# A change to a kernel

A Trainium2 kernel in raw Bass. Each change is traced through the code before it is run; then its result is given, and at the end why.

## The inputs

From the reference program:

~~~python
kernel_name = 'mk_gnn_preln_d4_gnn_r32_75fcd3'
~~~

The reference program's inputs, by name, type and shape:

~~~text
x: float32 [3125, 128]
src: int32 [100000]
dst: int32 [100000]
edge_type_16: int32 [100000]
edge_weight: float32 [100000]
L0_gnn_beta: float32 [1]
L0_gnn_eps: float32 [1]
L1_gnn_W1: float32 [128, 128]
L1_gnn_att_src1: float32 [4, 32]
L1_gnn_att_dst1: float32 [4, 32]
L1_gnn_b1: float32 [128]
L1_gnn_W2: float32 [128, 128]
L1_gnn_att_src2: float32 [4, 32]
L1_gnn_att_dst2: float32 [4, 32]
L1_gnn_b2: float32 [128]
L2_gnn_W: float32 [3, 128, 128]
L2_gnn_b: float32 [3, 128]
L2_gnn_gamma: float32 [3, 128]
L2_gnn_beta: float32 [3, 128]
L3_gnn_rel_weights: float32 [16, 128, 128]
L3_gnn_w_lin: float32 [128, 128]
L3_gnn_b_lin: float32 [128]
~~~

## The kernel

This version passes the check below. Parts that the changes do not touch are left out, as marked.

~~~python
from contextlib import ExitStack, contextmanager
import concourse.bass as bass
from concourse import mybir
FP32 = mybir.dt.float32
I32 = mybir.dt.int32
BF16 = mybir.dt.bfloat16
ALU = mybir.AluOpType
ACT = mybir.ActivationFunctionType
AX = mybir.AxisListType
P = 128
N_NODES, D = 3125, 128
N_EDGES = 100000
NT = -(-N_NODES // P)
NPAD = NT * P
LAST_ROWS = N_NODES - (NT - 1) * P
# ... lines 16 to 18 left out
CB = -(-NC_ // P)
# ... lines 20 to 29 left out
HEADS, HC = 4, 32
GROW3 = D + 4 * HEADS
N_RELS = 16
EPS = 1e-5
# ... lines 34 to 39 left out
SELECT = 20
# ... lines 41 to 44 left out
class Chain:
    def __init__(self, eng, sem, base=0):
        self.eng, self.sem, self.n, self.base = eng, sem, 0, base
    def __call__(self, ins):
        self.n += 1
        ins.then_inc(self.sem, 1)
        self.eng.wait_ge(self.sem, self.base + self.n)
# ... lines 52 to 60 left out
        def sb(name, shape, dt=FP32):
            return ctx.enter_context(nc.sbuf_tensor(f"{name}_{nc.next_id()}", shape, dt))
        def ps(name, shape, dt=FP32):
            return ctx.enter_context(nc.psum_tensor(f"{name}_{nc.next_id()}", shape, dt))
        def sem(name, for_pool_dma=False):
            s = nc.alloc_semaphore(f"{name}_{nc.next_id()}")
            if not for_pool_dma:
                sems.append(s)
            return s
        yield sb, ps, sem, (lambda: ctx.enter_context(nc.Block()))
def bc(ap, n):
    return ap.unsqueeze(len(ap.shape)).to_broadcast([*ap.shape, n])
def mid(ap, n):
    return ap.unsqueeze(1).to_broadcast([ap.shape[0], n, ap.shape[1]])
def at(i, n=1):
    return bass.ds(i, n)
def setup(nc, a, m):
    with phase(nc) as (sb, ps, sem, block_):
# ... lines 79 to 98 left out
        psum = ps("tp", [P, 2, 4, P])
        made, loaded, ends_in, cleared = sem("made"), sem("loaded"), sem("ends_in"), sem("cleared")
        keyed, spread = sem("keyed"), sem("spread")
# ... lines 102 to 105 left out
        stored, local, turned, taken, d_, b_in = sem("stored"), sem("local"), sem("turned"), sem("taken"), sem("d"), sem("b_in")
        block = block_()
# ... lines 108 to 110 left out
        def _(pool):
            kw = dict(allow_small_or_imprecise_dtypes=True)
# ... lines 113 to 132 left out
            for name, tile in (("src", raw[0]), ("dst", raw[1]), ("edge_type_16", raw[2]), ("edge_weight", w_raw)):
# ... lines 134 to 198 left out
        def _(pe):
            pe.wait_ge(local, 1)
            for b in range(CB):
                if b >= 2:
                    pe.wait_ge(taken, b - 1)
                for k in range(4):
                    last = nc.tensor.transpose(psum[:, b % 2, k, :], rec_pair[:, b, k * P:(k + 1) * P], m.ident[:, :])
                last.then_inc(turned, 1)
HEAD = 64
def cells(nc, m):
    with phase(nc) as (sb, ps, sem, block_):
# ... lines 210 to 212 left out
        ones, ones_b = sb("ones", [P, P]), sb("ones_b", [P, 1], BF16)
        of_tile = sb("of_tile", [P, CB, NT], BF16)
        tile_of = sb("tile_of", [P, NPP])
        before = sb("before", [P, CB * (CB + 1) // 2, P], BF16)
# ... lines 217 to 221 left out
        end, end_i = sb("end", [NT, NT]), sb("end_i", [NT, NT], I32)
        spread_base = sb("spread_base", [NT, NT, NT])
        first = sb("first", [P, CB, NT])
        row = [r.rearrange("p t f -> p (t f)")[0:1, 0:P * NT] for r in (m.acc[:, :, :], m.acc2[:, :, :])]
# ... lines 226 to 237 left out
        total, var, sq = sb("total", [P, NT]), sb("var", [P, NT]), sb("sq", [P, 2, D])
        centred, measured, bent = sem("centred"), sem("measured"), sem("bent")
        placed, var_ready, root, n2, root2, scattered = sem("placed"), sem("var_ready"), sem("root"), sem("n2"), sem("root2"), sem("scattered", True)
        empty = sb("empty", [P, NCH * 3 // 4])[:, :]
        psum = ps("rank", [P, 8, 512])
        tiles_in, numbered, split, totalled, counted, sized, summed, based, spread, offs, taken, ranked, select, d_ = (
# ... lines 244 to 250 left out
        block = block_()
        groups = [range(j, min(j + SELECT, P * b + P)) for b in range(CB) for j in range(P * b, P * b + P, SELECT)]
        per_block = -(-P // SELECT)
        @block.gpsimd
        def _(pool):
            nc.gpsimd.iota(kcol[:, :], [[P, KB]], 0, 1, allow_small_or_imprecise_dtypes=True)
            nc.gpsimd.iota(nowhere[:, :], [[0, CB], [P, P]], NOWHERE, 1, allow_small_or_imprecise_dtypes=True).then_inc(numbered, 1)
            nc.gpsimd.memset(empty, 1000.0).then_inc(filled, 1)
            pool.wait_ge(filled, 1)
            nc.gpsimd.memset(empty.rearrange("p (k c) -> p k c", c=3)[:, :, 2], 0.0).then_inc(blank, 1)
            pool.wait_ge(blanked, 64)
            pool.wait_ge(placed, 1)
            for j in range(HEAD):
                pool.indirect_dma_start(m.cells_dram[:, :], bass.IndirectOffsetOnAxis(ap=m.place[:, j:j + 1], axis=0), m.rec[:, j, :], None).then_inc(scattered, 16)
            pool.wait_ge(scattered, 16 * HEAD)
# ... lines 266 to 419 left out
        def _(pe):
# ... lines 421 to 438 left out
            flat = spread_base[:, :, :].rearrange("p a b -> p (a b)")
# ... lines 440 to 455 left out
    for gi, js in enumerate(SORTED):
# ... lines 457 to 465 left out
def source_tops(nc, m):
    RANGES = [(0, (KB - 1) * P), ((KB - 1) * P, NCH)]
    with phase(nc) as (sb, ps, sem, block_):
# ... lines 469 to 471 left out
        ev, rest, back = sb("ev", [P, P]), sb("rest", [P, P]), sb("back", [P, P])
# ... lines 473 to 481 left out
        psum = ps("alike", [P, 3, 8, P])
        tp = ps("tp", [P, 2, 512])
        moved = [sem(f"moved{g}", True) for g in range(R)]
        landed, made, tables_in, until_ready, until_out, until_in, rows_in0, rows_in1, prepped, stored, coded, code_turned = (
            sem(n) for n in ("landed", "made", "tables_in", "until_ready", "until_out", "until_in", "rows_in0", "rows_in1", "prepped", "stored", "coded", "code_turned"))
        rows_in, part_in = [rows_in0, rows_in1], [sem("part_in0"), sem("part_in1")]
        tiles_in, turned, copied, laid, peaked, seg_ready, seg_turned, seg_laid, spread, d_ = (
            sem(n) for n in ("tiles_in", "turned", "copied", "laid", "peaked", "seg_ready", "seg_turned", "seg_laid", "spread", "d"))
        block = block_()
        per_part = PART // 8
        @block.gpsimd
        def _(pool):
            nc.gpsimd.iota(shifts[:, :, :], [[1, BITS], [0, P]], 0, 0).then_inc(made, 1)
            sort_edges(nc, m, pool, moved, landed)
# ... lines 496 to 529 left out
        def _(dve):
# ... lines 531 to 585 left out
            flat = psum[:, :, :, :].rearrange("p r u e -> p (r u e)")
            split3(dve, step, v, flat[:, 0:NCH], [m.top_parts[:, :, k] for k in range(3)], all_rest[:, :], all_back[:, :])
        @block.scalar
        def _(act):
            for b in range(KB):
                act.wait_ge(turned, b + 1)
                cols = slice(b * P, (b + 1) * P)
                nc.scalar.activation(m.ends_col[:, :, cols], tp[:, b % 2, 0:2 * P].rearrange("p (c e) -> p c e", c=2), ACT.Copy)
                nc.scalar.activation(m.w_col[:, cols], tp[:, b % 2, 2 * P:3 * P], ACT.Copy).then_inc(copied, 1)
        @block.tensor
        def _(pe):
# ... lines 597 to 620 left out
            flat = psum[:, :, :, :].rearrange("p r u e -> p (r u e)")
# ... lines 622 to 625 left out
def edge_shares(nc, m):
    n_parts = NCH // PART
    with phase(nc) as (sb, ps, sem, block_):
# ... lines 629 to 631 left out
        psum = ps("tops", [P, 4, 512])
        row_in = [sem(f"row_in{k}") for k in range(3)]
        laid, told, summed, lowered, shared = (sem(n) for n in ("laid", "told", "summed", "lowered", "shared"))
        block = block_()
        @block.sync
        def _(sp):
            for q in range(n_parts):
                if q >= 3:
                    sp.wait_ge(laid, 4 * (q - 2))
                sp.dma_start(lo_row[q % 3][:, :], m.lo_dram[q * PART * P:(q + 1) * PART * P].rearrange("(o k) -> o k", o=1)
                             .to_broadcast([P, PART * P])).then_inc(row_in[q % 3], 16)
# ... lines 643 to 666 left out
        def _(act):
            for q in range(n_parts):
                act.wait_ge(lowered, q + 1)
                nc.scalar.activation(m.share_col[:, q * PART:(q + 1) * PART], gap[:, q % 2, :], ACT.Exp).then_inc(shared, 1)
        @block.tensor
        def _(pe):
            for q in range(n_parts):
                if q >= 4:
                    pe.wait_ge(summed, q - 3)
                for u in range(PART):
                    if u % 8 == 0:
                        pe.wait_ge(laid, 4 * q + u // 8 + 1)
                    last = nc.tensor.matmul(psum[:, q % 4, 3 * u:3 * u + 3], hot[q % 2][:, u * P:(u + 1) * P], m.top_parts[:, q * PART + u, :],
                                            start=True, stop=True)
                last.then_inc(told, 1)
TURNS = NCH // BB
RING = 3
STAGES = 4
HALVES = [range(c, min(c + 2, NCELLS)) for c in range(0, NCELLS, 2)]
def dense(nc, m):
    WIDTH = PLANES * P
    with phase(nc) as (sb, ps, sem, block_):
# ... lines 689 to 691 left out
        zeros_b, zeroed = sb("zeros_b", [P, 512], BF16), sem("zeroed")
        total = ps("total", [P, 8 * 512])
        spots = total[:, :].rearrange("p (s n) -> p s n", n=512)
        cleared, marked, summed, evicted, freed = (sem(n) for n in ("cleared", "marked", "summed", "evicted", "freed"))
        stored = [sem(f"stored{k}") for k in range(STAGES)]
        block = block_()
        @block.sync
        def _(sp):
            for i, cs in enumerate(HALVES):
                sp.wait_ge(evicted, i + 1)
                for c in cs:
                    d, t = c // NT, c % NT
                    sp.dma_start(m.ac_dram[t][:, :, d * P:(d + 1) * P], stage[:, i % STAGES, c % 2, :, :]).then_inc(stored[i % STAGES], 16)
            for k in range(STAGES):
                sp.wait_ge(stored[k], 16 * sum(len(cs) for cs in HALVES[k::STAGES]))
        @block.scalar
        def _(act):
# ... lines 709 to 711 left out
            end = end_of(0)
            for i, cs in enumerate(HALVES):
# ... lines 714 to 723 left out
                if i + 1 < len(HALVES) - 1:
                    end = end_of(i + 1)
# ... lines 726 to 733 left out
        def _(dve):
            v = nc.vector
            def mark(n):
# ... lines 737 to 739 left out
                v.tensor_tensor(to[:, b, :, 1, :], mid(m.iota[:, :], BB), bc(m.ends_col[:, 1, cols], P), ALU.is_equal).then_inc(marked, 1)
                v.tensor_tensor(from_[:, b, :, :], mid(m.iota[:, :], BB), bc(m.ends_col[:, 0, cols], P), ALU.is_equal).then_inc(marked, 1)
                dve.wait_ge(marked, 4 * n + 1)
                v.tensor_tensor(to[:, b, :, 0, :], to[:, b, :, 1, :], bc(m.w_col[:, cols], P), ALU.mult).then_inc(marked, 1)
                v.tensor_tensor(to[:, b, :, 2, :], to[:, b, :, 1, :], bc(m.share_col[:, cols], P), ALU.mult).then_inc(marked, 1)
            v.memset(fresh[:, :, :, :], 0.0).then_inc(cleared, 1)
            v.memset(zeros_b[:, :], 0.0).then_inc(cleared, 1)
            dve.wait_ge(cleared, 2)
            v.tensor_copy(fresh[:, 2, 1, :], m.ident[:, :])
            dve.wait_ge(zeroed, 1)
            v.tensor_copy(total[:, P:2 * P], m.ident[:, :]).then_inc(cleared, 1)
            v.sem_inc(freed, SPOTS)
            dve.wait_ge(cleared, 3)
# ... lines 753 to 755 left out
        def _(pe):
# ... lines 757 to 760 left out
            pe.wait_ge(cleared, 2)
# ... lines 762 to 764 left out
            pe.wait_ge(cleared, 3)
            word = word_of(0)
            need = need_of(word)
            for k in range(NCH // G):
# ... lines 769 to 773 left out
                for c in range(G):
                    u = (k * G + c) % BB
                    spot = pe.snap((word >> (3 * c)) & (SPOTS - 1), min_val=0, max_val=SPOTS - 1)
                    nc.tensor.matmul(spots[:, at(spot), 0:WIDTH].rearrange("p o n -> p (o n)"), from_[:, n % RING, u, :],
                                     to[:, n % RING, u, :, :].rearrange("p k d -> p (k d)"), start=False, stop=False, skip_group_check=True).then_inc(summed, 1)
# ... lines 779 to 785 left out
def l0_sum(nc, m):
    with phase(nc) as (sb, ps, sem, block_):
# ... lines 788 to 790 left out
        total = ps("total", [P, 8 * 512])
        strip_in = [sem(f"strip_in{k}") for k in range(L0_STRIPS)]
        d_, row_ready, used, closed, taken, flipped, based = (sem(n) for n in ("d", "row_ready", "used", "closed", "taken", "flipped", "based"))
        block = block_()
        blocks = [slice(k * 512, min(k * 512 + 512, NPAD)) for k in range(7)]
        groups = [range(t, min(t + 4, NT)) for t in range(0, NT, 4)]
        @block.sync
        def _(sp):
            for t in range(NT):
                if t >= L0_STRIPS:
                    sp.wait_ge(used, t - L0_STRIPS + 1)
                sp.dma_start(strip[:, t % L0_STRIPS, :], m.ac_dram[t][:, 2, :]).then_inc(strip_in[t % L0_STRIPS], 16)
        @block.vector
        def _(dve):
            v = nc.vector
            step = Chain(dve, d_)
            for t in range(NT):
                one = slice(t, t + 1)
                dve.wait_ge(strip_in[t % L0_STRIPS], 16 * (t // L0_STRIPS + 1))
                step(v.tensor_reduce(den[:, one], strip[:, t % L0_STRIPS, :], AX.X, ALU.add))
                step(v.scalar_tensor_tensor(den[:, one], den[:, one], 0.5, m.norm[:, one], ALU.max, ALU.mult))
                step(v.reciprocal(per_den[:, one], den[:, one]))
# ... lines 813 to 815 left out
            for g, tiles in enumerate(groups):
                dve.wait_ge(flipped, g + 1)
                cols = slice(g * 512, g * 512 + len(tiles) * P)
                into = m.x[:, tiles[0]:tiles[0] + len(tiles), :]
                step(v.tensor_tensor(into, into, total[:, cols].rearrange("p (t f) -> p t f", f=D), ALU.add))
        @block.scalar
        def _(act):
            for k, cols in enumerate(blocks):
                act.wait_ge(closed, k + 1)
                nc.scalar.activation(sums[:, cols], total[:, cols], ACT.Copy).then_inc(taken, 1)
        @block.tensor
        def _(pe):
            for t in range(NT):
                pe.wait_ge(row_ready, t + 1)
                for cols in blocks:
                    last = nc.tensor.matmul(total[:, cols], rows[:, t, :], strip[:, t % L0_STRIPS, cols], start=t == 0, stop=t == NT - 1)
                    if t == NT - 1:
                        last.then_inc(closed, 1)
                if t < NT - 1:
                    last.then_inc(used, 1)
            for g, tiles in enumerate(groups):
                pe.wait_ge(taken, g + 1)
# ... lines 838 to 881 stand in the diff
            for q, js in enumerate(groups):
                if q >= AHEAD:
                    pool.wait_ge(summed, q - AHEAD + 1)
# ... lines 885 to 911 stand in the diff
                pe.wait_ge(hot, gi + 1)
                for k, j in enumerate(js):
# ... lines 914 to 922 stand in the diff
        step(v.tensor_copy(part, rest))
# ... lines 924 to 972 stand in the diff
PIECE = HALF // 4
FLOOR = 3e38
def gat_layer(nc, m, weight, att_src, att_dst, bias, first):
    blocks = [slice(k * 512, min(k * 512 + 512, NPAD)) for k in range(7)]
    acc, acc2, h = (r.rearrange("p t f -> p (t f)") for r in (m.acc[:, :, :], m.acc2[:, :, :], m.h[:, :, :]))
    with phase(nc) as (sb0, ps0, sem0, block0):
        hw = sb0("hw", [P, NT, HEADS, 2 * HC])
        a_src, a_dst, b_row = sb0("a_src", [P, 2, NT, HEADS]), sb0("a_dst", [P, NT, HEADS]), sb0("b_row", [P, D])
        top = sb0("top", [P, NT, HEADS])
        att_rep = sb0("att_rep", [P, 3, HEADS, P])
        hwT = sb0("hwT", [P, NPAD])
        with phase(nc) as (sb, ps, sem, block_):
            w, att = sb("w", [P, D]), sb("att", [P, 2])
            low, high, att_h = sb("low", [P, HEADS]), sb("high", [P, HEADS]), sb("att_h", [P, 2, HEADS])
            psum = ps("proj", [P, 8, 512])
            w_in, att_in, d_, ready, done, taken, scored, noted, projected, laid = (
                sem(n) for n in ("w_in", "att_in", "d", "ready", "done", "taken", "scored", "noted", "projected", "laid"))
            block = block_()
            @block.sync
            def _(sp):
                sp.dma_start(w[:, :], weight).then_inc(w_in, 16)
                with nc.allow_non_contiguous_dma(reason="a number a partition"):
                    for k, v in enumerate((att_src, att_dst)):
                        sp.dma_start(att[:, k:k + 1], v.rearrange("h c -> (h c)").unsqueeze(1)).then_inc(att_in, 16)
                    sp.dma_start(b_row[:, :], row_of(bias)).then_inc(att_in, 16)
            @block.vector
            def _(dve):
                v = nc.vector
                step = Chain(dve, d_)
# ... lines 1002 to 1011 left out
                v.nop().then_inc(ready, 1)
                for t in range(NT):
                    dve.wait_ge(projected, t + 1)
                    v.tensor_copy(hw[:, t, :, 0:HC], psum[:, 2 + t % 4, 0:D].rearrange("p (h c) -> p h c", h=HEADS)).then_inc(laid, 1)
# ... lines 1016 to 1020 left out
            def _(act):
                for k, cols in enumerate(blocks):
                    act.wait_ge(done, k + 1)
                    nc.scalar.activation(hwT[:, cols], psum[:, k % 2, 0:cols.stop - cols.start], ACT.Copy).then_inc(taken, 1)
            @block.tensor
            def _(pe):
                pe.wait_ge(w_in, 16)
                for k, cols in enumerate(blocks):
                    if k >= 2:
                        pe.wait_ge(taken, k - 1)
                    nc.tensor.matmul(psum[:, k % 2, 0:cols.stop - cols.start], w[:, :], m.hT[:, cols], start=True, stop=True).then_inc(done, 1)
                for t in range(NT):
                    if t >= 4:
                        pe.wait_ge(laid, t - 3)
                    nc.tensor.matmul(psum[:, 2 + t % 4, 0:D], m.hT[:, t * P:(t + 1) * P], w[:, :], start=True, stop=True).then_inc(projected, 1)
                pe.wait_ge(taken, len(blocks))
                pe.wait_ge(ready, 1)
# ... lines 1038 to 1041 left out
        with phase(nc) as (sb, ps, sem, block_):
            row = sb("row", [P, HEADS, NPAD])
# ... lines 1044 to 1046 left out
            ones = sb("ones", [P, 1])
# ... lines 1048 to 1051 left out
            spread, taken, topped, masked = sem("spread"), sem("taken"), sem("topped"), sem("masked")
            mask_in, col_in, out = ([sem(f"{n}{k}") for k in range(2)] for n in ("mask_in", "col_in", "out"))
            ready, marked, turned, counted = (sem(n) for n in ("ready", "marked", "turned", "counted"))
            d_ = sem("d")
# ... lines 1056 to 1059 left out
            kind, into = (1, m.cnt) if first else (0, m.deg)
# ... lines 1061 to 1156 left out
BLOCKS = -(-HALF // P)
def gat_sums(nc, m, hw, a_src, b_row, top, att_rep, hwT):
# ... lines 1159 to 1161 left out
    acc, acc2, h_ = (r.rearrange("p t f -> p (t f)") for r in (m.acc[:, :, :], m.acc2[:, :, :], m.h[:, :, :]))
    with phase(nc) as (sb, ps, sem, block_):
        steep, flat = sb("steep", [P, 2, 2, HALF]), sb("flat", [P, 2, 2, HALF])
        count = sb("count", [P, 2, HALF])
        minus, diag = sb("minus", [P, P]), sb("diag", [P, BLOCKS, P])
        shared = sb("shared", [P, BLOCKS, P])
        both = shared[:, :, :].rearrange("p b n -> p (b n)")
# ... lines 1169 to 1174 left out
        psum = ps("sums", [P, 8, 512])
        peaked, exped, weighed, used = (sem(n) for n in ("peaked", "exped", "weighed", "used"))
        diag_made, lifted, laid = (sem(n) for n in ("diag_made", "lifted", "laid"))
        kept, across, shared_out, scaled, biased, split, curved, back, put = (
            sem(n) for n in ("kept", "across", "shared_out", "scaled", "biased", "split", "curved", "back", "put"))
        count_in = [sem(f"count_in{k}") for k in range(2)]
        block = block_()
# ... lines 1182 to 1193 left out
        def _(sp):
            for n in range(len(parts) * NT):
                h = parts[n // NT][0]
                if n >= 2:
                    sp.wait_ge(weighed, 2 * (n - 1))
                sp.dma_start(count[:, n % 2, :], m.ac_dram[n % NT][:, 1, h * HALF:(h + 1) * HALF]).then_inc(count_in[n % 2], 16)
        @block.scalar
        def _(act):
            def lay(j, r):
# ... lines 1203 to 1206 left out
                for q in (2 * pair, 2 * pair + 1):
                    into = (flat, steep)[kind][:, j % 2, kk, pieces[q]]
# ... lines 1209 to 1250 left out
        def _(dve):
            v = nc.vector
            def turn(j, kk):
                h, g = parts[j]
                tiles = slice(h * HALF // P, h * HALF // P + BLOCKS)
# ... lines 1256 to 1268 left out
            def scale(i):
                dve.wait_ge(shared_out, i + 1)
                v.tensor_tensor(by_block(y), across_view(i)[:, :, :, 0:HC], bc(share[:, :, :], HC), ALU.mult).then_inc(scaled, 1)
            def shift(i):
# ... lines 1273 to 1275 left out
                v.tensor_tensor(y2, y2, mid(b_row[:, g * 2 * HC:(g + 1) * 2 * HC], BLOCKS), ALU.add).then_inc(biased, 1)
# ... lines 1277 to 1315 left out
        def _(pe):
            def lift(j, r):
# ... lines 1318 to 1320 left out
                if r >= 2:
                    pe.wait_ge(laid, 16 * j + 2 * (r - 1))
# ... lines 1323 to 1331 left out
                last.then_inc(lifted, 1)
            def cross(i, bs):
                pe.wait_ge(kept, 4 * (i + 1))
                for b in bs:
                    w = min(P, HALF - b * P)
                    last = nc.tensor.transpose(psum[0:w, banks(i) + b // 4, b % 4 * P:(b % 4 + 1) * P], saved[:, b * P:b * P + w], m.ident[:, :])
                if bs[-1] == BLOCKS - 1:
                    last.then_inc(across, 1)
            def go_back(i, bs):
                pe.wait_ge(curved, i + 1)
                for b in bs:
                    w = min(P, HALF - b * P)
                    last = nc.tensor.transpose(psum[0:2 * HC, banks(i) + b // 4, b % 4 * P:b % 4 * P + w], y[0:w, b * 2 * HC:(b + 1) * 2 * HC], m.ident[0:w, 0:w])
                if bs[-1] == BLOCKS - 1:
                    last.then_inc(back, 1)
            for r in range(8):
                lift(0, r)
            for n in range(last_unit):
# ... lines 1350 to 1352 left out
                for q, piece in enumerate(pieces):
# ... lines 1354 to 1361 left out
                        cross(i - 1, range(9, BLOCKS))
                    if u == 17:
                        go_back(i - 1, range(0, 5))
                    if u == 18:
                        go_back(i - 1, range(5, 9))
                    if u == 19:
                        go_back(i - 1, range(9, BLOCKS))
                if i + 1 < len(parts) and 24 <= u < 40 and u % 2 == 0:
                    lift(i + 1, (u - 24) // 2)
# ... lines 1371 to 1418 stand in the diff
        w, xl = sb("w", [P, D]), sb("xl", [P, NT, D])
        strip = sb("strip", [P, STRIPS, NPAD])
        par = sb("par", [P, 3])
        pieces = [(s, min(s + 512, N_NODES)) for s in range(0, N_NODES, 512)]
        stats, mv = sb("stats", [P, len(pieces), 6]), sb("mv", [P, 2])
        scale, shift = sb("scale", [P, 1]), sb("shift", [P, 1])
        total = ps("total", [P, 8 * 512])
        w_in, p_in, done, taken, used, d_, var_ready, root = (
            sem(n) for n in ("w_in", "p_in", "done", "taken", "used", "d", "var_ready", "root"))
        strip_in = [sem(f"strip_in{k}") for k in range(STRIPS)]
        block = block_()
        blocks = [slice(k * 512, min(k * 512 + 512, N_NODES)) for k in range(7)]
        hT, lastT = m.hT[:, 0:N_NODES], m.lastT[:, 0:N_NODES]
        @block.sync
        def _(sp):
            sp.dma_start(w[:, :], weight).then_inc(w_in, 16)
            with nc.allow_non_contiguous_dma(reason="a number a partition"):
                for k, v in enumerate((b, gamma, beta)):
                    sp.dma_start(par[:, k:k + 1], v.unsqueeze(1)).then_inc(p_in, 16)
            for t in range(NT):
                if t >= STRIPS:
                    sp.wait_ge(used, t - STRIPS + 1)
                sp.dma_start(strip[:, t % STRIPS, :], m.ac_dram[t][:, 0, :]).then_inc(strip_in[t % STRIPS], 16)
        @block.tensor
        def _(pe):
            pe.wait_ge(w_in, 16)
            for t in range(NT):
                if t >= 4:
                    pe.wait_ge(taken, t - 3)
                nc.tensor.matmul(total[:, t % 4 * 512:t % 4 * 512 + D], m.hT[:, t * P:(t + 1) * P], w[:, :], start=True, stop=True).then_inc(done, 1)
            pe.wait_ge(taken, NT)
            for t in range(NT):
                pe.wait_ge(strip_in[t % STRIPS], 16 * (t // STRIPS + 1))
                into = strip[:, t % STRIPS, :]
                for cols in blocks:
                    last = nc.tensor.matmul(total[:, cols], xl[:, t, :], into[:, cols], start=t == 0, stop=t == NT - 1)
                last.then_inc(used, 1)
        @block.scalar
        def _(act):
            for t in range(NT):
                act.wait_ge(done, t + 1)
                nc.scalar.activation(xl[:, t, :], total[:, t % 4 * 512:t % 4 * 512 + D], ACT.Copy, scale=m.dinv[:, t:t + 1]).then_inc(taken, 1)
            act.wait_ge(var_ready, 1)
            nc.scalar.activation(scale[:, :], scale[:, :], ACT.Sqrt).then_inc(root, 1)
        @block.vector
        def _(dve):
# ... lines 1465 to 1476 left out
            v.tensor_scalar(scale[:, :], mv[:, 1:2], EPS, None, ALU.add).then_inc(var_ready, 1)
            dve.wait_ge(root, 1)
            step(v.reciprocal(scale[:, :], scale[:, :]))
            step(v.tensor_tensor(scale[:, :], scale[:, :], par[:, 1:2], ALU.mult))
            step(v.tensor_scalar(hT, lastT, mv[:, 0:1], scale[:, 0:1], ALU.subtract, ALU.mult))
            step(v.tensor_scalar(hT, hT, par[:, 2:3], 0.0, ALU.add, ALU.max))
def rgcn_table(nc, m, rel_weights):
    with phase(nc) as (sb, ps, sem, block_):
        w = sb("w", [P, N_RELS, D])
        rows = sb("rows", [P, 2, N_RELS, D])
        psum = ps("rel", [P, 2, 4, 512])
        w_in, done, taken = sem("w_in"), sem("done"), sem("taken")
        out = [sem("out0"), sem("out1")]
        block = block_()
        table = m.rel_dram.rearrange("(r t p) f -> t p r f", r=N_RELS, p=P)
        @block.sync
        def _(sp):
            sp.dma_start(w[:, :, :], rel_weights.rearrange("r i h -> i r h")).then_inc(w_in, 16)
            for t in range(NT):
                sp.wait_ge(taken, 4 * (t + 1))
                sp.dma_start(table[t], rows[:, t % 2, :, :]).then_inc(out[t % 2], 16)
            for k in range(2):
                sp.wait_ge(out[k], 16 * ((NT + 1 - k) // 2))
        @block.tensor
        def _(pe):
            pe.wait_ge(w_in, 16)
            for t in range(NT):
                for g in range(4):
                    if t >= 2:
                        pe.wait_ge(taken, 4 * (t - 2) + g + 1)
                    nc.tensor.matmul(psum[:, t % 2, g, :], m.hT[:, t * P:(t + 1) * P],
                                     w[:, 4 * g:4 * g + 4, :].rearrange("p r f -> p (r f)"), start=True, stop=True).then_inc(done, 1)
        @block.scalar
        def _(act):
            for t in range(NT):
                if t >= 2:
                    act.wait_ge(out[t % 2], 16 * (t // 2))
                for g in range(4):
# ... lines 1515 to 1546 stand in the diff
    m = Memory()
    with ExitStack() as ctx:
        def sb(name, shape, dt=FP32):
            return ctx.enter_context(nc.sbuf_tensor(name, shape, dt))
        m.iota, m.ident = sb("iota", [P, P]), sb("ident", [P, P])
        m.pcol = sb("pcol", [P, 1])
        m.beta, m.eps1 = sb("beta", [P, 1]), sb("eps1", [P, 1])
        m.x, m.h = sb("x", [P, NT, D]), sb("h", [P, NT, D])
        m.acc, m.acc2 = sb("acc", [P, NT, D]), sb("acc2", [P, NT, GROW3])
        m.dinv, m.cnt_inv, m.deg, m.cnt = (sb(n, [P, NT]) for n in ("dinv", "cnt_inv", "deg", "cnt"))
# ... lines 1557 to 1563 left out
        m.rel_dram = dram("rel_dram", [N_RELS * NPAD, D])
        m.first_dram, m.cell_dram = dram("first_dram", [NPP, NT]), dram("cell_dram", [4, NCH])
        m.cells_dram, m.ends_dram = dram("cells_dram", [P * NCH + P * P, 3]), dram("ends_dram", [NCELLS], I32)
        m.ac_dram = dram("ac_dram", [NT, P, PLANES, NPAD])
        m.mask_dram = dram("mask_dram", [NT, P, NPAD], BF16)
        m.tile_dram = dram("tile_dram", [NPP], I32)
        with ExitStack() as tables:
# ... lines 1571 to 1573 left out
            early_acc, early_acc2 = (r.rearrange("p t f -> p (t f)")[:, 0:2 * NCH].rearrange("p (k c) -> p k c", k=2) for r in (m.acc[:, :, :], m.acc2[:, :, :]))
# ... lines 1575 to 1580 left out
                setup(nc, a, m)
                m.rec, m.place = sb0("rec", [P, NPAIRS_PAD, 3]), sb0("place", [P, NPAIRS_PAD], I32)
                cells(nc, m)
                source_tops(nc, m)
            edge_shares(nc, m)
            dense(nc, m)
            l0_sum(nc, m)
        m.hT = sb("hT", [P, NPAD])
        if stop > 1:
# ... lines 1590 to 1618 stand in the diff
def kernel(**inputs):
    import numpy as _np
    import concourse.bacc as _bacc
    from concourse import mybir as _mybir
    from concourse.bass_utils import run_bass_kernel_spmd as _run
    nc = _bacc.Bacc("TRN2", target_bir_lowering=False, num_devices=1)
    arrays, args = {}, {}
    for name in _INS:
        v = _np.ascontiguousarray(inputs[name])
# ... lines 1628 to 1633 left out
~~~

## The check

Each version is built for the chip and then run in the instruction-level simulator with its race detector on. The run must end, and the outputs must be finite and agree with the reference within bounds. A version can fail by a data race, a semaphore race, a deadlock, NaN or inf, wrong values, a read of memory that it has not written, or a refusal by the build. The simulator fills memory that was never written with NaN and refuses most reads of bytes that still belong to an earlier tile.

## Change 1, to the kernel above

~~~diff
--- before.py
+++ after.py
@@ -838,44 +838,113 @@
                 for k, t in enumerate(tiles):
                     last = nc.tensor.transpose(total[:, g * 512 + k * P:g * 512 + (k + 1) * P], sums[:, t * P:(t + 1) * P], m.ident[:, :])
                 last.then_inc(flipped, 1)
-def layernorm_relu(nc, m, out):
+def norm_turn(nc, m, add, along):
+    groups = [range(t, min(t + 4, NT)) for t in range(0, NT, 4)]
+    columns = [slice(b * 512, min(b * 512 + 512, NPAD)) for b in range(7)]
     with phase(nc) as (sb, ps, sem, block_):
-        total, var = sb("total", [P, NT]), sb("var", [P, NT])
-        sq = sb("sq", [P, NT, D])
-        d_, var_ready, root = sem("d"), sem("var_ready"), sem("root")
+        stats, mv, rstd = sb("stats", [P, NT, 6]), sb("mv", [P, NT, 2]), sb("rstd", [P, NT])
+        came, went = ps("came", [P, 2, 4, P]), ps("went", [P, 2, 4, P])
+        back, added, measured, told, var_ready, root, normed, flipped, taken, d_ = (
+            sem(n) for n in ("back", "added", "measured", "told", "var_ready", "root", "normed", "flipped", "taken", "d"))
+        if along:
+            diag, ones = sb("diag", [P, NT, P]), sb("ones", [P, P])
+            pos, safe = sb("pos", [P, NT]), sb("safe", [P, NT])
+            row = ps("row", [P, 2, 512])
+            lifted, degree_root, spread, laid, row_taken = (sem(n) for n in ("lifted", "degree_root", "spread", "laid", "row_taken"))
         block = block_()
+        hT = m.hT[:, :].rearrange("p (t n) -> p t n", t=NT)
+        @block.tensor
+        def _(pe):
+            if add:
+                for g, tiles in enumerate(groups):
+                    if g >= 2:
+                        pe.wait_ge(added, g - 1)
+                    for k, t in enumerate(tiles):
+                        last = nc.tensor.transpose(came[:, g % 2, k, :], hT[:, t, :], m.ident[:, :])
+                    last.then_inc(back, 1)
+            if along:
+                pe.wait_ge(spread, 1)
+                flat = diag[:, :, :].rearrange("p t d -> p (t d)")
+                for b, cols in enumerate(columns):
+                    if b >= 2:
+                        pe.wait_ge(row_taken, b - 1)
+                    nc.tensor.matmul(row[:, b % 2, 0:cols.stop - cols.start], ones[:, :], flat[:, cols], start=True, stop=True).then_inc(laid, 1)
+            for g, tiles in enumerate(groups):
+                pe.wait_ge(normed, tiles[-1] + 1)
+                if g >= 2:
+                    pe.wait_ge(taken, g - 1)
+                for k, t in enumerate(tiles):
+                    last = nc.tensor.transpose(went[:, g % 2, k, :], m.h[:, t, :], m.ident[:, :])
+                last.then_inc(flipped, 1)
+        @block.scalar
+        def _(act):
+            if along:
+                act.wait_ge(lifted, 1)
+                nc.scalar.activation(safe[:, :], safe[:, :], ACT.Sqrt).then_inc(degree_root, 1)
+            act.wait_ge(var_ready, 1)
+            nc.scalar.activation(rstd[:, :], rstd[:, :], ACT.Sqrt).then_inc(root, 1)
+            if along:
+                for b, cols in enumerate(columns):
+                    act.wait_ge(laid, b + 1)
+                    nc.scalar.activation(m.dinv_row[:, cols], row[:, b % 2, 0:cols.stop - cols.start], ACT.Copy).then_inc(row_taken, 1)
+            for g, tiles in enumerate(groups):
+                act.wait_ge(flipped, g + 1)
+                n = len(tiles)
+                nc.scalar.activation(hT[:, tiles[0]:tiles[0] + n, :], went[:, g % 2, 0:n, :], ACT.Relu).then_inc(taken, 1)
         @block.vector
         def _(dve):
             v = nc.vector
             step = Chain(dve, d_)
-            step(v.tensor_reduce(total[:, :], m.x[:, :, :], AX.X, ALU.add))
-            step(v.tensor_scalar(total[:, :], total[:, :], 1.0 / D, None, ALU.mult))
-            step(v.tensor_tensor(out[:, :, 0:D], m.x[:, :, :], bc(total[:, :], D), ALU.subtract))
-            step(v.tensor_tensor(sq[:, :, :], out[:, :, 0:D], out[:, :, 0:D], ALU.mult))
-            step(v.tensor_reduce(var[:, :], sq[:, :, :], AX.X, ALU.add))
-            v.tensor_scalar(var[:, :], var[:, :], 1.0 / D, EPS, ALU.mult, ALU.add).then_inc(var_ready, 1)
+            if along:
+                v.memset(ones[:, :], 1.0)
+                step(v.tensor_scalar(m.cnt_inv[:, :], m.cnt[:, :], 1.0, None, ALU.max))
+                step(v.reciprocal(m.cnt_inv[:, :], m.cnt_inv[:, :]))
+                step(v.tensor_scalar(pos[:, :], m.deg[:, :], 0.0, None, ALU.is_gt))
+                step(v.tensor_tensor(safe[:, :], m.deg[:, :], pos[:, :], ALU.mult))
+                step(v.tensor_tensor(safe[:, :], safe[:, :], pos[:, :], ALU.subtract))
+                v.tensor_scalar(safe[:, :], safe[:, :], 1.0, None, ALU.add).then_inc(lifted, 1)
+            for g, tiles in enumerate(groups):
+                if add:
+                    n = len(tiles)
+                    into = m.x[:, tiles[0]:tiles[0] + n, :]
+                    dve.wait_ge(back, g + 1)
+                    v.tensor_tensor(into, into, came[:, g % 2, 0:n, :], ALU.add).then_inc(added, 1)
+                    dve.wait_ge(added, g + 1)
+                for t in tiles:
+                    v.bn_stats(stats[:, t, :], m.x[:, t, :]).then_inc(measured, 1)
+            dve.wait_ge(measured, NT)
+            for t in range(NT):
+                v.bn_aggr(mv[:, t, :], stats[:, t, :]).then_inc(told, 1)
+            dve.wait_ge(told, NT)
+            v.tensor_scalar(rstd[:, :], mv[:, :, 1], EPS, None, ALU.add).then_inc(var_ready, 1)
+            if along:
+                dve.wait_ge(degree_root, 1)
+                step(v.reciprocal(safe[:, :], safe[:, :]))
+                step(v.tensor_tensor(m.dinv[:, :], safe[:, :], pos[:, :], ALU.mult))
+                v.tensor_tensor(diag[:, :, :], mid(m.ident[:, :], NT), bc(m.dinv[:, :], P), ALU.mult).then_inc(spread, 1)
             dve.wait_ge(root, 1)
-            step(v.reciprocal(var[:, :], var[:, :]))
-            step(v.tensor_tensor(out[:, :, 0:D], out[:, :, 0:D], bc(var[:, :], D), ALU.mult))
-            step(v.tensor_scalar(out[:, :, 0:D], out[:, :, 0:D], 0.0, None, ALU.max))
-        @block.scalar
-        def _(act):
-            act.wait_ge(var_ready, 1)
-            nc.scalar.activation(var[:, :], var[:, :], ACT.Sqrt).then_inc(root, 1)
+            step(v.reciprocal(rstd[:, :], rstd[:, :]))
+            for t in range(NT):
+                v.tensor_scalar(m.h[:, t, :], m.x[:, t, :], mv[:, t, 0:1], rstd[:, t:t + 1], ALU.subtract, ALU.mult).then_inc(normed, 1)
 def tile_times(pe, word, k, scale):
     down = P.bit_length() - scale.bit_length()
     return pe.snap((word >> (5 * k + down)) & (31 * scale), min_val=0, max_val=31 * scale)
 AHEAD = 16
 SLOTS = AHEAD * G
-def relation_sum(nc, m):
+def relation_sum(nc, m, weight, b_lin, out_dram):
     groups = [range(j, min(j + G, NPAIRS)) for j in range(0, NPAIRS, G)]
+    quads = [range(t, min(t + 4, NT)) for t in range(0, NT, 4)]
     with phase(nc) as (sb, ps, sem, block_):
         ring = sb("ring", [P, SLOTS, D])
         onehot = sb("onehot", [P, U, P])
-        zeros = sb("zeros", [P, 512])
+        zeros_b = sb("zeros_b", [P, 512], BF16)
+        w, b_row = sb("w", [P, D]), sb("b_row", [P, D])
         total = ps("total", [P, 8 * 512])
+        proj = total[:, 7 * 512:].rearrange("p (k f) -> p k f", f=D)
         fetched = [sem(f"fetched{k}", True) for k in range(AHEAD)]
         cleared, hot, summed, closed, d_ = (sem(n) for n in ("cleared", "hot", "summed", "closed", "d"))
+        w_in, projected, proj_out, ready, tanhed, final, stored = (
+            sem(n) for n in ("w_in", "projected", "proj_out", "ready", "tanhed", "final", "stored"))
         block = block_()
         @block.gpsimd
         def _(pool):
@@ -885,27 +954,67 @@
                 for j in js:
                     pool.indirect_dma_start(ring[:, j % SLOTS, :], None, m.rel_dram[:, :],
                                             bass.IndirectOffsetOnAxis(ap=m.rel_pair[:, j:j + 1], axis=0)).then_inc(fetched[q % AHEAD], 16)
+        @block.sync
+        def _(sp):
+            sp.dma_start(w[:, :], weight).then_inc(w_in, 16)
+            sp.dma_start(b_row[:, :], row_of(b_lin)).then_inc(w_in, 16)
+            for b, tiles in enumerate(quads):
+                sp.wait_ge(final, b + 1)
+                if tiles[-1] < NT - 1:
+                    sp.dma_start(out_dram[tiles[0] * P:(tiles[-1] + 1) * P, :].rearrange("(t p) f -> p t f", p=P),
+                                 m.x[:, tiles[0]:tiles[-1] + 1, :]).then_inc(stored, 16)
+                else:
+                    sp.dma_start(out_dram[(NT - 1) * P:, :], m.x[0:LAST_ROWS, NT - 1, :]).then_inc(stored, 16)
+            sp.wait_ge(stored, 16 * len(quads))
+        @block.scalar
+        def _(act):
+            for t in range(NT):
+                act.wait_ge(projected, t + 1)
+                nc.scalar.activation(m.acc2[:, t, 0:D], proj[:, t % 4, :], ACT.Copy).then_inc(proj_out, 1)
+            for b, tiles in enumerate(quads):
+                act.wait_ge(ready, b + 1)
+                some = m.acc[:, tiles[0]:tiles[-1] + 1, 0:D]
+                nc.scalar.activation(some, some, ACT.Tanh).then_inc(tanhed, 1)
         @block.vector
         def _(dve):
             v = nc.vector
-            v.memset(zeros[:, :], 0.0).then_inc(cleared, 1)
+            step = Chain(dve, d_)
+            v.memset(zeros_b[:, :], 0.0).then_inc(cleared, 1)
             for gi, js in enumerate(groups):
                 if gi >= R:
                     dve.wait_ge(summed, gi - R + 1)
                 for j in js:
                     last = v.tensor_scalar(onehot[:, j % U, :], m.iota[:, :], m.loc_pair[:, j:j + 1], None, ALU.is_equal)
                 last.then_inc(hot, 1)
-            step = Chain(dve, d_)
+                if gi == 2 * AHEAD:
+                    dve.wait_ge(w_in, 32)
+                    dve.wait_ge(proj_out, NT)
+                    step(v.tensor_tensor(m.acc2[:, :, 0:D], m.acc2[:, :, 0:D], mid(b_row[:, :], NT), ALU.add))
             dve.wait_ge(closed, 1)
-            for b in range(7):
-                tiles = slice(4 * b, min(4 * b + 4, NT))
-                n = min(4 * b + 4, NT) - 4 * b
-                step(v.tensor_copy(m.acc[:, tiles, 0:D], total[:, b * 512:b * 512 + n * D].rearrange("p (t f) -> p t f", f=D)))
+            def add_up(b):
+                tiles, n = quads[b], len(quads[b])
+                some, cols = slice(tiles[0], tiles[0] + n), slice(b * 512, b * 512 + n * D)
+                step(v.tensor_tensor(m.acc[:, some, 0:D], total[:, cols].rearrange("p (t f) -> p t f", f=D), bc(m.cnt_inv[:, some], D), ALU.mult))
+                v.tensor_tensor(m.acc[:, some, 0:D], m.acc[:, some, 0:D], m.acc2[:, some, 0:D], ALU.add).then_inc(ready, 1)
+            def end(b):
+                some = slice(quads[b][0], quads[b][-1] + 1)
+                dve.wait_ge(tanhed, b + 1)
+                v.tensor_tensor(m.x[:, some, :], m.x[:, some, :], m.acc[:, some, 0:D], ALU.add).then_inc(final, 1)
+            for b in range(len(quads)):
+                add_up(b)
+                if b >= 1:
+                    end(b - 1)
+            end(len(quads) - 1)
         @block.tensor
         def _(pe):
             pe.wait_ge(cleared, 1)
             for b in range(7):
-                nc.tensor.matmul(total[:, b * 512:(b + 1) * 512], zeros[:, 0:P], zeros[:, :], start=True, stop=False)
+                nc.tensor.matmul(total[:, b * 512:(b + 1) * 512], zeros_b[:, 0:P], zeros_b[:, :], start=True, stop=False, skip_group_check=True)
+            pe.wait_ge(w_in, 32)
+            for t in range(NT):
+                if t >= 4:
+                    pe.wait_ge(proj_out, t - 3)
+                nc.tensor.matmul(proj[:, t % 4, :], m.hT[:, t * P:(t + 1) * P], w[:, :], start=True, stop=True).then_inc(projected, 1)
             for gi, js in enumerate(groups):
                 word = pe.value_load(m.word_row[0:1, gi + 1:gi + 2])
                 pe.wait_ge(fetched[gi % AHEAD], 16 * (G * (gi // AHEAD) + len(js)))
@@ -914,9 +1023,8 @@
                     col = tile_times(pe, word, k, D)
                     last = nc.tensor.matmul(total[:, at(col, D)], onehot[:, j % U, :], ring[:, j % SLOTS, :], start=False, stop=False, skip_group_check=True)
                 last.then_inc(summed, 1)
-            for b in range(7):
-                last = nc.tensor.matmul(total[:, b * 512:(b + 1) * 512], zeros[:, 0:P], zeros[:, :], start=False, stop=True)
-            last.then_inc(closed, 1)
+            pe.wait_ge(summed, len(groups))
+            pe.nop(nofuse=True).then_inc(closed, 1)
 def split3(dve, step, v, x, parts, rest, back):
     step(v.tensor_copy(rest, x))
     for k, part in enumerate(parts):
@@ -924,49 +1032,6 @@
         step(v.tensor_copy(back, part))
         if k < 2:
             step(v.tensor_tensor(rest, rest, back, ALU.subtract))
-def flip_nodes(nc, m, src, dst):
-    with phase(nc) as (sb, ps, sem, block_):
-        psum = ps("flip", [P, 2, 4, P])
-        flipped, taken = sem("flipped"), sem("taken")
-        block = block_()
-        groups = [range(t, min(t + 4, NT)) for t in range(0, NT, 4)]
-        @block.tensor
-        def _(pe):
-            for g, tiles in enumerate(groups):
-                if g >= 2:
-                    pe.wait_ge(taken, g - 1)
-                for k, t in enumerate(tiles):
-                    last = nc.tensor.transpose(psum[:, g % 2, k, :], src[:, t, 0:D], m.ident[:, :])
-                last.then_inc(flipped, 1)
-        @block.scalar
-        def _(act):
-            for g, tiles in enumerate(groups):
-                act.wait_ge(flipped, g + 1)
-                n = len(tiles)
-                nc.scalar.activation(dst[:, tiles[0] * P:(tiles[0] + n) * P].rearrange("p (k e) -> p k e", k=n),
-                                     psum[:, g % 2, 0:n, :], ACT.Copy).then_inc(taken, 1)
-def project(nc, m, weight, out, scale=None):
-    with phase(nc) as (sb, ps, sem, block_):
-        w = sb("w", [P, D])
-        psum = ps("proj", [P, 4, 512])
-        w_in, done, taken = sem("w_in"), sem("done"), sem("taken")
-        block = block_()
-        @block.sync
-        def _(sp):
-            sp.dma_start(w[:, :], weight).then_inc(w_in, 16)
-        @block.tensor
-        def _(pe):
-            pe.wait_ge(w_in, 16)
-            for t in range(NT):
-                if t >= 4:
-                    pe.wait_ge(taken, t - 3)
-                nc.tensor.matmul(psum[:, t % 4, 0:D], m.hT[:, t * P:(t + 1) * P], w[:, :], start=True, stop=True).then_inc(done, 1)
-        @block.scalar
-        def _(act):
-            for t in range(NT):
-                act.wait_ge(done, t + 1)
-                kw = {} if scale is None else {"scale": scale[:, t:t + 1]}
-                nc.scalar.activation(out[:, t, 0:D], psum[:, t % 4, 0:D], ACT.Copy, **kw).then_inc(taken, 1)
 def row_of(v):
     return v.unsqueeze(0).to_broadcast([P, v.shape[0]])
 HALF = -(-N_NODES // 64) * 32
@@ -1371,48 +1436,6 @@
             i = len(parts) - 1
             cross(i, range(BLOCKS))
             go_back(i, range(BLOCKS))
-def add_to_x(nc, m, src):
-    with phase(nc) as (sb, ps, sem, block_):
-        block = block_()
-        @block.vector
-        def _(dve):
-            nc.vector.tensor_tensor(m.x[:, :, :], m.x[:, :, :], src, ALU.add)
-def dinv_along(nc, m):
-    with phase(nc) as (sb, ps, sem, block_):
-        diag, ones = sb("diag", [P, NT, P]), sb("ones", [P, P])
-        psum = ps("along", [P, 7 * 512])
-        pos, safe = sb("pos", [P, NT]), sb("safe", [P, NT])
-        d_, ready, done, lifted, root = sem("d"), sem("ready"), sem("done"), sem("lifted"), sem("root")
-        block = block_()
-        @block.vector
-        def _(dve):
-            v = nc.vector
-            step = Chain(dve, d_)
-            v.memset(ones[:, :], 1.0)
-            step(v.tensor_scalar(m.cnt_inv[:, :], m.cnt[:, :], 1.0, None, ALU.max))
-            step(v.reciprocal(m.cnt_inv[:, :], m.cnt_inv[:, :]))
-            step(v.tensor_scalar(pos[:, :], m.deg[:, :], 0.0, None, ALU.is_gt))
-            step(v.tensor_tensor(safe[:, :], m.deg[:, :], pos[:, :], ALU.mult))
-            step(v.tensor_tensor(safe[:, :], safe[:, :], pos[:, :], ALU.subtract))
-            v.tensor_scalar(safe[:, :], safe[:, :], 1.0, None, ALU.add).then_inc(lifted, 1)
-            dve.wait_ge(root, 1)
-            step(v.reciprocal(safe[:, :], safe[:, :]))
-            step(v.tensor_tensor(m.dinv[:, :], safe[:, :], pos[:, :], ALU.mult))
-            v.tensor_tensor(diag[:, :, :], mid(m.ident[:, :], NT), bc(m.dinv[:, :], P), ALU.mult).then_inc(ready, 1)
-            dve.wait_ge(done, 1)
-            v.tensor_copy(m.dinv_row[:, :], psum[:, 0:NPAD])
-        @block.scalar
-        def _(act):
-            act.wait_ge(lifted, 1)
-            nc.scalar.activation(safe[:, :], safe[:, :], ACT.Sqrt).then_inc(root, 1)
-        @block.tensor
-        def _(pe):
-            pe.wait_ge(ready, 1)
-            flat = diag[:, :, :].rearrange("p t d -> p (t d)")
-            for b in range(7):
-                cols = slice(b * 512, min(b * 512 + 512, NPAD))
-                last = nc.tensor.matmul(psum[:, cols], ones[:, :], flat[:, cols], start=True, stop=True)
-            last.then_inc(done, 1)
 STRIPS = 5
 def gcn_layer(nc, m, l, weight, b, gamma, beta):
     with phase(nc) as (sb, ps, sem, block_):
@@ -1515,32 +1538,6 @@
                     act.wait_ge(done, 4 * t + g + 1)
                     nc.scalar.activation(rows[:, t % 2, 4 * g:4 * g + 4, :].rearrange("p r f -> p (r f)"),
                                          psum[:, t % 2, g, :], ACT.Copy).then_inc(taken, 1)
-def rgcn_finish(nc, m, b_lin, out_dram):
-    with phase(nc) as (sb, ps, sem, block_):
-        b_row = sb("b_row", [P, D])
-        b_in, d_, ready, tanhed, final, out = (sem(n) for n in ("b_in", "d", "ready", "tanhed", "final", "out"))
-        block = block_()
-        @block.sync
-        def _(sp):
-            sp.dma_start(b_row[:, :], row_of(b_lin)).then_inc(b_in, 16)
-            sp.wait_ge(final, 1)
-            sp.dma_start(out_dram[0:(NT - 1) * P, :].rearrange("(t p) f -> p t f", p=P), m.x[:, 0:NT - 1, :]).then_inc(out, 16)
-            sp.dma_start(out_dram[(NT - 1) * P:, :], m.x[0:LAST_ROWS, NT - 1, :]).then_inc(out, 16)
-            sp.wait_ge(out, 32)
-        @block.vector
-        def _(dve):
-            v = nc.vector
-            step = Chain(dve, d_)
-            step(v.tensor_tensor(m.acc[:, :, 0:D], m.acc[:, :, 0:D], bc(m.cnt_inv[:, :], D), ALU.mult))
-            step(v.tensor_tensor(m.acc[:, :, 0:D], m.acc[:, :, 0:D], m.acc2[:, :, 0:D], ALU.add))
-            dve.wait_ge(b_in, 16)
-            v.tensor_tensor(m.acc[:, :, 0:D], m.acc[:, :, 0:D], mid(b_row[:, :], NT), ALU.add).then_inc(ready, 1)
-            dve.wait_ge(tanhed, 1)
-            v.tensor_tensor(m.x[:, :, :], m.x[:, :, :], m.acc[:, :, 0:D], ALU.add).then_inc(final, 1)
-        @block.scalar
-        def _(act):
-            act.wait_ge(ready, 1)
-            nc.scalar.activation(m.acc[:, :, 0:D], m.acc[:, :, 0:D], ACT.Tanh).then_inc(tanhed, 1)
 class Memory:
     pass
 def gnn_kernel(nc, a, out_dram, stop=99):
@@ -1590,29 +1587,19 @@
             with ExitStack() as middle:
                 def sb1(name, shape):
                     return middle.enter_context(nc.sbuf_tensor(name, shape, FP32))
-                layernorm_relu(nc, m, m.h)
-                flip_nodes(nc, m, m.h, m.hT)
+                norm_turn(nc, m, False, False)
                 gat_layer(nc, m, a["L1_gnn_W1"], a["L1_gnn_att_src1"], a["L1_gnn_att_dst1"], a["L1_gnn_b1"], True)
                 gat_layer(nc, m, a["L1_gnn_W2"], a["L1_gnn_att_src2"], a["L1_gnn_att_dst2"], a["L1_gnn_b2"], False)
-                flip_nodes(nc, m, m.hT[:, :].rearrange("p (t n) -> p t n", t=NT), m.h[:, :, :].rearrange("p t f -> p (t f)"))
-                add_to_x(nc, m, m.h[:, :, :])
         if stop > 2:
             with ExitStack() as late:
                 m.lastT = late.enter_context(nc.sbuf_tensor("lastT", [P, NPAD], FP32))
                 m.dinv_row = late.enter_context(nc.sbuf_tensor("dinv_row", [P, NPAD], FP32))
-                dinv_along(nc, m)
-                layernorm_relu(nc, m, m.h)
-                flip_nodes(nc, m, m.h, m.hT)
+                norm_turn(nc, m, True, True)
                 for l in range(3):
                     gcn_layer(nc, m, l, a["L2_gnn_W"][l], a["L2_gnn_b"][l], a["L2_gnn_gamma"][l], a["L2_gnn_beta"][l])
-                flip_nodes(nc, m, m.hT[:, :].rearrange("p (t n) -> p t n", t=NT), m.h[:, :, :].rearrange("p t f -> p (t f)"))
-                add_to_x(nc, m, m.h[:, :, :])
-        layernorm_relu(nc, m, m.h)
-        flip_nodes(nc, m, m.h, m.hT)
+        norm_turn(nc, m, True, False)
         rgcn_table(nc, m, a["L3_gnn_rel_weights"])
-        project(nc, m, a["L3_gnn_w_lin"], m.acc2)
-        relation_sum(nc, m)
-        rgcn_finish(nc, m, a["L3_gnn_b_lin"], out_dram)
+        relation_sum(nc, m, a["L3_gnn_w_lin"], a["L3_gnn_b_lin"], out_dram)
 _INS = ['x', 'src', 'dst', 'edge_type_16', 'edge_weight', 'L0_gnn_beta', 'L0_gnn_eps', 'L1_gnn_W1', 'L1_gnn_att_src1',
         'L1_gnn_att_dst1', 'L1_gnn_b1', 'L1_gnn_W2', 'L1_gnn_att_src2', 'L1_gnn_att_dst2', 'L1_gnn_b2', 'L2_gnn_W',
         'L2_gnn_b', 'L2_gnn_gamma', 'L2_gnn_beta', 'L3_gnn_rel_weights', 'L3_gnn_w_lin', 'L3_gnn_b_lin']
~~~

### Trace

1. The hunks, in order.
- Hunk 1a: `layernorm_relu` becomes `norm_turn(add, along)`. New PSUM `came`, `went` [P,2,4,P] and `row` [P,2,512]; SBUF `stats`, `mv`, `rstd`, `diag`, `ones`, `pos`, `safe`; semaphores `back`, `added`, `measured`, `told`, `normed`, `flipped`, `taken`, `lifted`, `degree_root`, `spread`, `laid`, `row_taken`.
- Hunk 1b: `relation_sum` gains `w`, `b_row`, BF16 `zeros_b`, and `proj`, which is columns 3584 onward of `total`.
- Hunk 2: new SP and ScalarE programs; VectorE bias add at `gi == 2 * AHEAD`, `add_up`, `end`; 25 projection matmuls on PE.
- Hunk 3: the closing matmuls with `stop=True` become `pe.wait_ge(summed, len(groups))` and a nop that increments `closed`.
- Hunks 4 to 6: `flip_nodes`, `project`, `add_to_x`, `dinv_along`, `rgcn_finish` are removed.
- Hunk 7: the calls are rewired.

2. Numbers. NT = 25, NPAD = 3200, LAST_ROWS = 53. `groups` and `quads` have 7 entries, the last being `range(24, 25)`. `columns[6]` is 3072:3200.

3. Banks in `norm_turn`. `came[:, s]` is 4 × 128 fp32 = 2 KiB, one bank per slot if the tensor starts on a bank. `came`, `went` and `row` take 2 + 2 + 2 = 6 of 8 banks. The passing `flip` and `tp` tensors have this shape and every size is a multiple of 2 KiB, so slots stay bank-aligned.

4. `came` ring. Can PE overwrite a slot under the add? For g = 2 PE waits `added >= 1`, raised by the add that read slot 0. For g = 6 it waits `added >= 5`, the add of g = 4, slot 0. VectorE waits `back >= g + 1` before reading, and `added >= g + 1` before `bn_stats` reads `m.x`. Ring and read-after-write both close.

5. `hT` is read by PE and later written by ScalarE in the same phase. The Relu write of group g waits `flipped >= g + 1`. That follows `normed`, which follows `dve.wait_ge(back, 7)` in VectorE's program. All reads of `hT` are complete first.

6. Statistics. `measured >= 25` precedes `bn_aggr`, `told >= 25` precedes the read of `mv[:, :, 1]`, then `var_ready`, `root` and the stepped reciprocal. `bn_stats` into 6 columns and `bn_aggr` into 2 match the shapes of `stats` and `mv` in `gcn_layer`. Both pointer scalars are fp32 from partition 0. Relu moves after the transpose and is elementwise. Padding rows with zero variance give 1/sqrt(EPS), finite. `m.h` now holds values before Relu; the printed layers read `m.hT`, and the omitted lines that use `h` cannot be checked.

7. `along` path, is there a cycle? VectorE: `lifted`, statistics, `var_ready`, waits `degree_root`, raises `spread`, waits `root`. ScalarE: `lifted`, `degree_root`, `var_ready`, `root`, then `laid`. PE: `came` transposes, `spread`, row matmuls, then `normed`. `root` is raised before ScalarE waits on `laid`, so `normed` does not depend on the row copies. Row ring: b = 2 waits `row_taken >= 1`, b = 6 waits `>= 5`. The `ones` memset carries no semaphore, as in `dinv_along`, and a stepped instruction follows it at once. No cycle forms.

8. `went` ring: g = 0 waits `normed >= 4`, g = 6 waits `normed >= 25` and `taken >= 5`. Slot reuse is ordered.

9. The residual add. `gnn_kernel` formerly flipped `hT` and added to `x` after each layer; now `norm_turn(True, ...)` does it at the next stage's start. `cnt` and `deg` are written in the GAT layers before the `along` call. The order of values is unchanged.

10. `proj` ring in `relation_sum`. `proj[:, k, :]` is columns 3584 + 128k to 3712 + 128k of `total`. With k = 0..3 all four slots lie in columns 3584 to 4096, bank 7, on all 128 partitions. The removed `project` used `psum[:, t % 4, 0:D]` of [P, 4, 512], one bank per slot.
- PE: t = 0..3 issue with no wait on `proj_out`; `if t >= 4: pe.wait_ge(proj_out, t - 3)`.
- ScalarE: `act.wait_ge(projected, t + 1)`, then reads `proj[:, t % 4, :]`.
- t = 0: the matmul ends, `projected` = 1, ScalarE reads columns 3584:3712. The matmuls t = 1, 2, 3 write columns 3712:4096 and wait on nothing from ScalarE.
- t = 12: PE waits `proj_out >= 9` (copy of t = 8), writes slot 0 while copies 9, 10, 11 read slots 1 to 3.
- t = 24: waits `proj_out >= 21`; copies 21 to 23 are unordered against it.

Does any line keep ScalarE's read and PE's write out of bank 7 together? The wait protects only the slot's bytes. The Trainium skill, PSUM — Partial Sum Buffer, states that two engines on one bank and quadrant collide even at disjoint columns, and that guarding must go by bank. Nothing orders these pairs on any schedule: a PSUM bank conflict.

11. Written-bits of bank 7. Each projection has `start=True`, is a single matmul and overwrites; later starts clear bits, not data. The values alone would survive. The dynamic matmuls: `total[:, at(col, D)]` with `max_val = 31 * scale`, so col can be declared up to 3968, inside bank 7. Real tiles end at 24, column 3200; which tile padded pairs name is in lines left out. The first group's matmuls do not wait `proj_out >= 25`, a second possible overlap with the last copies.

12. Closing. The nop follows `summed >= len(groups)`, and `summed` rides on the last matmul of each group, so `closed` signals completion. No matmul now carries `stop=True` for banks 0 to 6. The same skill page says the last-matmul flag has no observable effect; how the simulator treats it is not in the printed lines. `dense` also reads accumulators without a stop. BF16 zeros on both operands are legal for TensorE.

13. Bias. At gi = 32 VectorE waits `w_in >= 32` (both DMAs) and `proj_out >= 25`, raised before PE enters the groups, so no cycle. The count of `groups` depends on omitted constants; 100000 edges give at least 782 pairs, and 5-bit fields in one word bound G at 6, so gi = 32 is reached.

14. Tail. `add_up(b)` reads bank b after `closed`; ScalarE touches only SBUF then. Tanh waits `ready`, `end` waits `tanhed`, stores wait `final`. `end(0)` reads `acc` tiles 0 to 3 while Tanh writes tiles 4 to 7, disjoint. Seven stores give `stored` = 112, waited in full. Quad 6 takes the else branch with 53 rows; quads 0 to 5 cover rows 0 to 3072.

15. Weighing. `norm_turn` closes at every ring. The bank 7 sharing of step 10 is unordered on every schedule and is met at the first projection copy, ahead of the open points in steps 11 and 12. The forecast is a data race as a PSUM bank conflict between the copy of `proj[:, 0, :]` and the following projection matmuls.

Verdict before the run: it fails with a data race (chance of passing: 17 in 100).

### Result

The version failed with a data race.

~~~text
PsumBankConflict: PSUM bank conflict (core 0): Activation READ(total_48592) and the earlier PE WRITE(total_48592) both use PSUM bank 7, partitions 0-31, and nothing orders them: the earlier instruction is PE instruction #8712 and engine Activation is only synchronized with PE instructions through #8709.
Prior Instruction I-52374 :  PE Matmult out=[dt.float32@total_48592_set+3968:[[4096, 128], [1, 128]]] in=[dt.float32@w_48590_set:[[128, 128], [1, 128]], dt.float32@hT_set+384:[[3200, 128], [1, 128]]] start_tensor_calc=True stop_tensor_calc=True tile_size=(128, 128) tile_position=(0, 0)  update:S[projected_48615]++1
Current Instruction I-51250 : ACT Activation wait:S[projected_48615]>=1 out=[dt.float32@acc2_set:[[3600, 128], [1, 128]]] in=[dt.float32@total_48592_set+3584:[[4096, 128], [1, 128]], 0, 1, 0] func=ActivationFunctionType.Copy  update:S[proj_out_48616]++1
~~~

## Trying a fix

Step 10 found this fault: the ScalarE read at column 3584 is copy t = 0, synchronized through PE #8709, and unordered #8712 at 3968 is t = 3. All `proj` slots share bank 7, so writing and copying must alternate per bank; step 11's possible overlap needs a wait too.

~~~diff
--- before.py
+++ after.py
@@ -969,7 +969,7 @@
         @block.scalar
         def _(act):
-            for t in range(NT):
-                act.wait_ge(projected, t + 1)
-                nc.scalar.activation(m.acc2[:, t, 0:D], proj[:, t % 4, :], ACT.Copy).then_inc(proj_out, 1)
+            for b, tiles in enumerate(quads):
+                act.wait_ge(projected, b + 1)
+                nc.scalar.activation(m.acc2[:, tiles[0]:tiles[-1] + 1, 0:D], proj[:, 0:len(tiles), :], ACT.Copy).then_inc(proj_out, 1)
             for b, tiles in enumerate(quads):
                 act.wait_ge(ready, b + 1)
@@ -989,5 +989,5 @@
                 if gi == 2 * AHEAD:
                     dve.wait_ge(w_in, 32)
-                    dve.wait_ge(proj_out, NT)
+                    dve.wait_ge(proj_out, len(quads))
                     step(v.tensor_tensor(m.acc2[:, :, 0:D], m.acc2[:, :, 0:D], mid(b_row[:, :], NT), ALU.add))
             dve.wait_ge(closed, 1)
@@ -1012,8 +1012,11 @@
                 nc.tensor.matmul(total[:, b * 512:(b + 1) * 512], zeros_b[:, 0:P], zeros_b[:, :], start=True, stop=False, skip_group_check=True)
             pe.wait_ge(w_in, 32)
-            for t in range(NT):
-                if t >= 4:
-                    pe.wait_ge(proj_out, t - 3)
-                nc.tensor.matmul(proj[:, t % 4, :], m.hT[:, t * P:(t + 1) * P], w[:, :], start=True, stop=True).then_inc(projected, 1)
+            for b, tiles in enumerate(quads):
+                if b >= 1:
+                    pe.wait_ge(proj_out, b)
+                for k, t in enumerate(tiles):
+                    last = nc.tensor.matmul(proj[:, k, :], m.hT[:, t * P:(t + 1) * P], w[:, :], start=True, stop=True)
+                last.then_inc(projected, 1)
+            pe.wait_ge(proj_out, len(quads))
             for gi, js in enumerate(groups):
                 word = pe.value_load(m.word_row[0:1, gi + 1:gi + 2])
~~~

PE fills bank 7 with a quad and raises `projected`; ScalarE copies it and raises `proj_out` before the next quad starts. Both counts end at 7, and the VectorE bias wait follows. The last PE wait holds the dynamic matmuls back until bank 7 is read. ScalarE waits only on PE there, so no cycle forms. The remaining risk is the unclosed accumulation groups of step 12 or a fault in left-out lines; a pass is likely. Chance of passing: 86 in 100.

The patched version passed the check.

The run confirms that the simulator reports nothing once TensorE and ScalarE alternate on bank 7 by quad; the patched version was not run on a chip. That cures the fault and gives up the overlap of one tile's copy with later tiles' projections. "step 11's possible overlap needs a wait too" guesses at left-out lines: the last `pe.wait_ge(proj_out, len(quads))` may be more order than needed.

## Why change 1 failed

The rule comes from the message and agrees with the Trainium skill, PSUM — Partial Sum Buffer: two engines may not use one bank and quadrant unordered, even at disjoint columns. The removed `project` passed with the same waits because `psum[:, t % 4, 0:D]` on [P, 4, 512] gave each slot a bank. A chip would be harmed when the accesses overlap: that page reports a collision error and mostly wrong data for the reader (not run).

The trace in hindsight. Step 10 decided it. Step 13 has a false clause: in the failing version, when PE enters the groups it has waited only for `proj_out >= 21`, so 25 need not be raised yet, as step 11 says. Its conclusion of no cycle stands, since the copies wait only on `projected`. Step 9 is loose: the flip and add came once after the two GAT layers and once after the three GCN layers, not after each layer.

Step 11's second overlap rests on left-out lines, and the run does not settle it: the patched version holds the group matmuls until the last copy is done. The pass does settle, for the simulator only, step 12's doubt about the missing `stop=True` and step 6's about `m.h` holding values before Relu. Step 13 bounded G and the count of `groups` without their constants, which are left out, and step 3 assumed bank alignment; the pass is consistent with both.

To carry over. When a change moves a ring of matmul outputs into a slice of a larger PSUM tensor, compute the bank of each slot. If slots share a bank and quadrant, per-slot waits do not keep TensorE's writes apart from another engine's reads or writes there, and the waits must cover all of that bank and quadrant.
